# A change to a kernel

A Trainium2 kernel in raw Bass. Each change is traced through the code before it is run; then its result is given, and at the end why.

## The inputs

From the reference program:

~~~python
kernel_name = 'mk_hybrid_d1_jaxref_r8_3f8856'
~~~

The reference program's inputs, by name, type and shape:

~~~text
L0_attn_a_x: float32 [2, 1024, 128]
L0_attn_a_norm_w: float32 [128]
L0_attn_a_in_proj_w: float32 [512, 128]
L0_attn_a_conv_w: float32 [256, 1, 4]
L0_attn_a_conv_b: float32 [256]
L0_attn_a_x_proj_w: float32 [40, 256]
L0_attn_a_dt_proj_w: float32 [256, 8]
L0_attn_a_dt_proj_b: float32 [256]
L0_attn_a_A_log: float32 [256, 16]
L0_attn_a_D: float32 [256]
L0_attn_a_out_proj_w: float32 [128, 256]
L0_attn_b_norm_w: float32 [128]
L0_attn_b_in_proj_w: float32 [772, 128]
L0_attn_b_conv_w: float32 [512, 4]
L0_attn_b_conv_b: float32 [512]
L0_attn_b_dt_bias: float32 [4]
L0_attn_b_A_log: float32 [4]
L0_attn_b_D: float32 [4]
L0_attn_b_ssm_norm_w: float32 [256]
L0_attn_b_out_proj_w: float32 [128, 256]
L0_attn_b_post_norm_w: float32 [128]
L0_attn_b_gate_w: float32 [384, 128]
L0_attn_b_up_w: float32 [384, 128]
L0_attn_b_down_w: float32 [128, 384]
L0_ffn_gate_weight: float32 [8, 128]
L0_ffn_shared_gate_up: float32 [1876, 128]
L0_ffn_shared_down: float32 [128, 938]
L0_ffn_experts_gate_up: float32 [8, 1876, 128]
L0_ffn_experts_down: float32 [8, 128, 938]
~~~

## The kernel

This version passes the check below. Parts that the changes do not touch are left out, as marked.

~~~python
import itertools
from contextlib import ExitStack
import numpy as np
import concourse.bass as bass
from concourse import mybir
F32 = mybir.dt.float32
F32R = mybir.dt.float32r
I32 = mybir.dt.int32
ALU = mybir.AluOpType
ACT = mybir.ActivationFunctionType
AX = mybir.AxisListType
P = 128
BATCH, SEQ = 2, 1024
T = BATCH * SEQ
CH = 512
NCH = T // CH
DI = 256
FT = DI // P
TAPS = 4
NST = 16
RANK = 8
PADC = 4
PADDED = SEQ + PADC
EXPERTS = 8
INTER = 938
NI = 7
TAIL = INTER - NI * P
UT = 64
GU = 2 * NI * P + UT + TAIL
GW = 2 * INTER
TOP = 2
TT = T // P
TILES = NI + 1
RING = 3
GATHERS = 8
SLOT_TILES = (TOP * T + EXPERTS * (P - 1)) // P
HALVES = (INTER // 2 + 1, INTER // 2 - 1)
EW = 2 * GW + 2 * TILES * P
NPRE = (NCH - 1) * TILES
NFC = EXPERTS + TT + SLOT_TILES + EXPERTS - 1 + SLOT_TILES + 2 + P
VA_NORM, VA_CB, VA_DTB, VA_D, VA_ALOG = 0, 1, 3, 5, 7
VB_NORM, VB_POST, VB_SSM, VB_CB, VB_D = 39, 40, 41, 43, 47
VA_TAPS, VB_TAPS = 49, 57
NV = 73
class Core:
    def __init__(self, nc, ctx):
        self.nc, self.ctx = nc, ctx
    def sb(self, name, shape, dt=F32, ctx=None):
        return (ctx or self.ctx).enter_context(self.nc.sbuf_tensor(name, shape, dt))
    def twin(self, name, shape, ctx):
        with ExitStack() as brief:
            rounded = self.sb(name + "_rounded", shape, F32R, ctx=brief)
        return self.sb(name, shape, F32, ctx=ctx), rounded
    def sem(self, name, ctx=None):
        return (ctx or self.ctx).enter_context(self.nc.semaphore(name))
def cols(c):
    return slice(c * CH, (c + 1) * CH)
def load_stage(k, d):
    nc = k.nc
    k.x = k.sb("x", [P, T])
    k.xn = k.sb("xn", [P, T])
    k.vec = k.sb("vec", [P, NV])
    k.ones = k.sb("ones", [P, P])
    k.eye = k.sb("eye", [P, P])
    k.half = k.sb("half", [P, P])
    k.eps = k.sb("eps", [P, 4])
    k.ps = k.ctx.enter_context(nc.psum_tensor("ps", [P, 8, CH], F32))
    k.x_loaded = [k.sem(f"x_loaded{c}") for c in range(NCH)]
    k.vec_loaded = k.sem("vec_loaded")
    k.eye_loaded = k.sem("eye_loaded")
    k.masks = k.sb("masks", [P, 2, P])
    k.fc = k.sb("fc", [P, NFC])
    k.places = k.sb("places", [P, TOP * TT + SLOT_TILES])
    k.cent = k.sb("cent", [P, P])
    k.one = k.sb("one", [P, P])
    k.w_gate = k.sb("w_gate", [P, EXPERTS])
    k.raw_gu, k.sh_gu = k.twin("sh_gu", [P, 2, GU], k.ctx)
    k.raw_dn, k.sh_dn = k.twin("sh_dn", [P, TILES, 2, P], k.ctx)
    k.xn_rows = nc.dram_tensor("xn_rows", (1 + TOP * T, P), F32, kind="Internal").ap()
    k.token_rows = nc.dram_tensor("token_rows", ((TOP * T + SLOT_TILES * P), P), F32, kind="Internal").ap()
    k.first_row = k.sem("first_row")
    k.outputs_sent = k.sem("outputs_sent")
    k.gathered = [k.sem(f"gathered{b}") for b in range(GATHERS)]
    k.gap_zero, k.shared_loaded = k.sem("gap_zero"), k.sem("shared_loaded")
    k.shared_high, k.shared_ready = k.sem("shared_high"), k.sem("shared_ready")
    k.cent_set, k.eps_set = k.sem("cent_set"), k.sem("eps_set")
    with nc.Block() as block:
        @block.sync
        def _(sp):
            for c in range(NCH):
                sp.dma_start(k.x[:, cols(c)], d["xT"][:, cols(c)]).then_inc(k.x_loaded[c], 16)
            sp.dma_start(k.vec[:, :], d["vec"]).then_inc(k.vec_loaded, 16)
            sp.dma_start(k.eye[:, :], d["eye"]).then_inc(k.eye_loaded, 16)
            sp.dma_start(k.fc[:, :], d["fc"].partition_broadcast(P)).then_inc(k.eye_loaded, 16)
            sp.dma_start(k.places[:, :], d["places"]).then_inc(k.eye_loaded, 16)
            sp.dma_start(k.masks[:, :, :], d["masks"]).then_inc(k.eye_loaded, 16)
            sp.dma_start(k.w_gate[:, :], d["w_gateF"]).then_inc(k.eye_loaded, 16)
        @block.gpsimd
        def _(pool):
            nc.gpsimd.memset(k.one[:, :], 1.0)
            nc.gpsimd.memset(k.raw_gu[:, 1, 2 * NI * P + TAIL:2 * NI * P + UT], 0.0)\
                .then_inc(k.gap_zero, 1)
        @block.vector
        def _(dve):
            nc.vector.memset(k.ones[:, :], 1.0 / P)
            nc.vector.memset(k.half[:, :], 1.0 / DI)
            for i, eps in enumerate((1e-5, 1e-5 * 1e-5 / (1.0 + 1e-5), 1e-5 * 1e-6 / (1.0 + 1e-6), 1e-6)):
                last = nc.vector.memset(k.eps[:, i:i + 1], eps)
            last.then_inc(k.eps_set, 1)
def load_shared(k, d, sp):
    sp.wait_ge(k.gap_zero, 1)
    n = 2 * NI * P + TAIL
    sp.dma_start(k.raw_gu[:, 1, 0:n], d["gu_shared"][:, 0:n]).then_inc(k.shared_loaded, 16)
    sp.dma_start(k.raw_gu[:, 1, GU - TAIL:GU], d["gu_shared"][:, n:n + TAIL]).then_inc(k.shared_loaded, 16)
    sp.dma_start(k.raw_dn[:, :, 1, :], d["dn"][0, :, :].rearrange("(i p) m -> p i m", p=P))\
        .then_inc(k.shared_loaded, 16)
def split_shared(k, pool):
    nc = k.nc
    pool.wait_ge(k.shared_loaded, 48)
    pool.wait_ge(k.gap_zero, 1)
    for a in (0, GU // 2):
        nc.gpsimd.tensor_copy(k.sh_gu[:, 0, a:a + GU // 2], k.raw_gu[:, 1, a:a + GU // 2]).then_inc(k.shared_high, 1)
        yield
    nc.gpsimd.tensor_copy(k.sh_dn[:, :, 0, :], k.raw_dn[:, :, 1, :]).then_inc(k.shared_high, 1)
    yield
    pool.wait_ge(k.shared_high, 3)
    for a in range(0, GU, 475):
        b = min(a + 475, GU)
        nc.gpsimd.tensor_tensor(k.sh_gu[:, 1, a:b], k.raw_gu[:, 1, a:b], k.sh_gu[:, 0, a:b].bitcast(F32),
                                ALU.subtract).then_inc(k.shared_ready, 1)
        yield
    for i in (0, TILES // 2):
        j = i + TILES // 2
        nc.gpsimd.tensor_tensor(k.sh_dn[:, i:j, 1, :], k.raw_dn[:, i:j, 1, :], k.sh_dn[:, i:j, 0, :].bitcast(F32),
                                ALU.subtract).then_inc(k.shared_ready, 1)
        yield
class Norm:
    def __init__(self, k, tag, sem, sq_at, joint_at, plain_at, place, small, loaded=None):
        self.k, self.nc = k, k.nc
        self.sq_at, self.joint_at, self.plain_at, self.place, self.small, self.loaded = \
            sq_at, joint_at, plain_at, place, small, loaded
        self.centred, self.squared, self.var_ready, self.joint_log, self.plain_log, self.joint_ready, self.plain_ready, \
            self.kept, self.scaled, self.normed = [sem(f"{tag}_{n}") for n in (
                "centred squared var_ready joint_log plain_log joint_ready plain_ready kept scaled normed").split()]
    CENT, VAR = 4, 0
    def of_tensor(self, pe):
        k, nc = self.k, self.nc
        pe.wait_ge(k.cent_set, 1)
        def variance(c):
            pe.wait_ge(self.squared, c + 1)
            nc.tensor.matmul(k.ps[:, self.VAR + c, :], k.ones[:, :], self.sq_at(c), start=True, stop=True)\
                .then_inc(self.var_ready, 1)
        for c in range(NCH):
            if self.loaded is not None:
                pe.wait_ge(self.loaded[c], 16)
            nc.tensor.matmul(k.ps[:, self.CENT + c, :], k.cent[:, :], k.x[:, cols(c)], start=True, stop=True)\
                .then_inc(self.centred, 1)
        for c in range(NCH):
            variance(c)
    def of_scalar(self, act):
        k, nc = self.k, self.nc
        def square(c):
            act.wait_ge(self.centred, c + 1)
            nc.scalar.activation(self.sq_at(c), k.ps[:, self.CENT + c, :], ACT.Square).then_inc(self.squared, 1)
        nc.scalar.preload_act_table_set("natural_log")
        act.wait_ge(k.eps_set, 1)
        for c in range(NCH):
            square(c)
        for c in range(NCH):
            act.wait_ge(self.var_ready, c + 1)
            nc.scalar.activation(self.joint_at(c), k.ps[:, self.VAR + c, :], ACT.Ln, bias=self.small)\
                .then_inc(self.joint_log, 1)
# ... lines 173 to 175 left out
            act.wait_ge(self.joint_log, c + 1)
            nc.scalar.activation(self.joint_at(c), self.joint_at(c), ACT.Exp, scale=-0.5).then_inc(self.joint_ready, 1)
        for c in range(NCH):
            act.wait_ge(self.plain_log, c + 1)
            nc.scalar.activation(self.plain_at(c), self.plain_at(c), ACT.Exp, scale=-0.5).then_inc(self.plain_ready, 1)
    def keep_centred(self, dve):
        k, nc = self.k, self.nc
        for c in range(NCH):
            dve.wait_ge(self.squared, c + 1)
            nc.vector.tensor_copy(k.xn[:, cols(c)], k.ps[:, self.CENT + c, :]).then_inc(self.kept, 1)
    def scale(self, dve):
        k, nc = self.k, self.nc
        for c in range(NCH):
            dve.wait_ge(self.joint_ready, c + 1)
            nc.vector.tensor_tensor(self.place(c), k.ps[:, self.CENT + c, :], self.joint_at(c), ALU.mult)\
                .then_inc(self.scaled, 1)
    def of_pool(self, pool):
        k, nc = self.k, self.nc
        for c in range(NCH):
            pool.wait_ge(self.kept, c + 1)
            pool.wait_ge(self.plain_ready, c + 1)
            nc.gpsimd.tensor_tensor(k.xn[:, cols(c)], k.xn[:, cols(c)], self.plain_at(c), ALU.mult)\
                .then_inc(self.normed, 1)
def mixer_a_stage(k, d):
    nc, ps = k.nc, k.ps
    stage = ExitStack()
    sb = lambda name, shape, dt=F32: k.sb("a_" + name, shape, dt, ctx=stage)
    counters, spent = ExitStack(), []
    def sem(name):
        spent.append(k.sem("a_" + name, counters))
        return spent[-1]
    STEPS = NST * FT
    DEPTH = 4
    WAITING = 6
    FEED = 6
    BY_POOL = [NST + 10, 2 * NST + 5, 2 * NST + 10] + [3 * NST + n for n in (3, 6, 9, 12)]
    BY_VECTOR = [m for m in range(NST * NCH) if m not in BY_POOL]
    def fed(m):
        return len([i for i in BY_VECTOR if i <= m]), len([i for i in BY_POOL if i <= m])
    LAG = 3
    RING = 4
    w_in = sb("w_in", [P, 2 * DI])
    w_tap = sb("w_tap", [P, FT, TAPS, P])
    yz = sb("yz", [P, FT, CH])
    taps = yz[:, :, :].rearrange("p f (a m) -> p f a m", a=TAPS)
    w_x = sb("w_x", [P, FT, 40])
    w_dt = sb("w_dt", [40, DI])
    w_out = sb("w_out", [P, FT, P])
    skip = sb("skip", [P, FT, P])
    xp = sb("xp", [P, BATCH, PADDED])
    neg_a = sb("neg_a", [P, FT, NST])
    u, sz, delta, du = [sb(n, [P, FT, T]) for n in ("u", "sz", "delta", "du")]
    sel = sb("sel", [64, 32, P], F32R)
    rows = sb("rows", [64, T], F32R)
    x_rows = sb("x_rows", [40, T])
    c_rows = nc.dram_tensor("c_rows", (2 * NST, T), F32, kind="Internal").ap()
    decayed_in = sb("b_u", [P, FEED, CH])
    b_sb = sb("b_sb", [P, 2, CH])
    h = sb("h", [P, DEPTH, CH])
    hc = sb("hc", [P, WAITING, CH])
    c_sb = sb("c_sb", [P, RING, CH])
    state = sb("state", [P, STEPS])
    Y, B, O, A = 0, 2, 4, 5
    NA = 3
    w_loaded, taps_loaded, pad_zero, folded, taps_ready, skip_ready, sel_set, a_ready, first_ready, first_read, o_ready, \
        o_read, u_ready, rows_high, rows_kept, rows_done, rest_done, exp_done, log_done, delta_ready, du_ready, \
        z_ready, b_ready, rows_stored, decay_ready, bu_ready, scanned, saved, hc_ready, y_added, yz_ready, \
        x_folded, z_first, next_log, next_rstd, next_normed = [sem(n) for n in (
            "w_loaded taps_loaded pad_zero folded taps_ready skip_ready sel_set a_ready first_ready first_read o_ready "
            "o_read u_ready rows_high rows_kept rows_done rest_done exp_done log_done delta_ready du_ready "
            "z_ready b_ready rows_stored decay_ready bu_ready scanned saved hc_ready y_added yz_ready "
            "x_folded z_first next_log next_rstd next_normed").split()]
    c_loaded = [sem(f"c_loaded{i}") for i in range(RING)]
    b_loaded = [sem(f"b_loaded{i}") for i in range(2)]
    fed_by_pool = sem("fed_by_pool")
    norm = Norm(k, "na", sem, sq_at=lambda c: delta[:, 0, cols(c)], joint_at=lambda c: du[:, 0, cols(c)],
                plain_at=lambda c: du[:, 1, cols(c)],
                place=lambda c: xp[:, c // 2, PADC + (c % 2) * CH:PADC + (c % 2 + 1) * CH], small=k.eps[:, 1:2],
                loaded=k.x_loaded)
    TAPS0, TAPS1, PROJECT, XPROJ, DT0, DT1, Z0, Z1, CENTRE0, VAR0, CENTRE1, VAR1, CENTRE2, VAR2 = range(14)
    USES = [[TAPS0, TAPS1, XPROJ, DT0, DT1, Z0, Z1], [TAPS0, TAPS1, PROJECT, XPROJ, DT0, DT1, Z0, Z1],
            [TAPS0, TAPS1, PROJECT, XPROJ, DT0, DT1, Z0, Z1], [CENTRE0, VAR0, PROJECT, CENTRE1, VAR1, CENTRE2, VAR2],
            [PROJECT]]
    def use(g, what):
        return sum(len(v) for v in USES[:g]) + USES[g].index(what)
    with stage, nc.Block() as block:
        @block.sync
        def _(sp):
            sp.dma_start(yz[:, :, :].rearrange("p f c -> p (f c)"), d["tapsA"].partition_broadcast(P))\
                .then_inc(taps_loaded, 16)
            sp.dma_start(w_in[:, :], d["w_inA"]).then_inc(w_loaded, 16)
            sp.dma_start(w_x[:, :, :], d["w_xA"]).then_inc(w_loaded, 16)
            sp.dma_start(w_dt[32:40, :], d["w_dtA"]).then_inc(w_loaded, 16)
            sp.dma_start(w_out[:, :, :], d["w_outA"]).then_inc(w_loaded, 16)
            load_shared(k, d, sp)
            sp.dma_start(k.xn_rows[0:1, :], d["eye"][0:1, :]).then_inc(k.first_row, 16)
            for g in range(NCH):
                sp.wait_ge(rows_kept, g + 1)
                sp.dma_start(c_rows[:, cols(g)], x_rows[0:2 * NST, cols(g)]).then_inc(rows_stored, 16)
                sp.wait_ge(rows_stored, (g + 1) * 16)
                for n in range(NST):
                    m = g * NST + n
                    if m >= RING:
                        sp.wait_ge(hc_ready, (m - RING + 1) * FT)
                    sp.dma_start(c_sb[:, m % RING, :], c_rows[NST + n:NST + n + 1, cols(g)].partition_broadcast(P))\
                        .then_inc(c_loaded[m % RING], 16)
                    if m + 2 in BY_POOL:
                        i = BY_POOL.index(m + 2)
                        if i >= 2:
                            sp.wait_ge(fed_by_pool, i - 1)
                        sp.dma_start(b_sb[:, i % 2, :], c_rows[n + 2:n + 3, cols(g)].partition_broadcast(P))\
                            .then_inc(b_loaded[i % 2], 16)
        @block.tensor
        def _(pe):
            def convolution(c, f, bank, first=0, end=TAPS):
                b, t0 = divmod(c * CH, SEQ)
                for tap in range(first, end):
                    off = PADC + t0 - (TAPS - 1) + tap
                    last = nc.tensor.matmul(ps[:, bank, :], w_tap[:, f, tap, :], xp[:, b, off:off + CH],
                                            start=(tap == 0), stop=(tap == TAPS - 1))
                return last
            def z_of(c, f, bank):
                b, t0 = divmod(c * CH, SEQ)
                return nc.tensor.matmul(ps[:, bank, :], w_in[:, DI + f * P:DI + (f + 1) * P],
                                        xp[:, b, PADC + t0:PADC + t0 + CH], start=True, stop=True)
            def u_done(c):
                if c:
                    pe.wait_ge(u_ready, c)
                else:
                    pe.wait_ge(first_read, FT)
            def x_proj(c, bank):
                u_done(c)
                for f in range(FT):
                    last = nc.tensor.matmul(ps[0:40, bank, :], w_x[:, f, :], u[:, f, cols(c)],
                                            start=(f == 0), stop=(f == FT - 1))
                return last
            def dt_proj(c, f, bank):
                pe.wait_ge(rows_kept, c + 1)
                return nc.tensor.matmul(ps[:, bank, :], w_dt[32:40, f * P:(f + 1) * P], x_rows[32:40, cols(c)],
                                        start=True, stop=True)
            def project(g, bank):
                pe.wait_ge(yz_ready, (g + 1) * FT)
                for f in range(FT):
                    last = nc.tensor.matmul(ps[:, bank, :], w_out[:, f, :], yz[:, f, :], start=(f == 0), stop=(f == FT - 1))
                return last
            def in_turn(g, what):
                n = use(g, what)
                if n:
                    pe.wait_ge(o_read, n)
                if what in (TAPS0, TAPS1):
                    convolution(g + 1, what - TAPS0, O, 0, TAPS // 2)
                    return
                if what in (CENTRE0, CENTRE1, CENTRE2):
                    c = (what - CENTRE0) // 2
                    last = nc.tensor.matmul(ps[:, O, :], k.cent[:, :], k.x[:, cols(c)], start=True, stop=True)
                elif what in (VAR0, VAR1, VAR2):
                    c = (what - VAR0) // 2
                    last = nc.tensor.matmul(ps[:, O, :], k.ones[:, :], delta[:, 0, cols(c)], start=True, stop=True)
                elif what == PROJECT:
                    last = project(g - 1, O)
                elif what == XPROJ:
                    last = x_proj(g + 1, O)
                elif what in (DT0, DT1):
                    last = dt_proj(g + 1, what - DT0, O)
                else:
                    last = z_of(g + 1, what - Z0, O)
                last.then_inc(o_ready, 1)
            def between(g, n):
                if g + 1 < NCH:
                    if n in (0, 3):
                        in_turn(g, TAPS0 + n // 3)
# ... lines 347 to 411 left out
            in_turn(NCH, PROJECT)
        @block.scalar
        def _(act):
            def both(v, c):
                return v[:, :, cols(c)]
            def conv_bias(f):
                return k.vec[:, VA_CB + f:VA_CB + f + 1]
            def dt_bias(f):
                return k.vec[:, VA_DTB + f:VA_DTB + f + 1]
            def keep_rows(c, bank):
                nc.scalar.activation(x_rows[:, cols(c)], ps[0:40, bank, :], ACT.Copy).then_inc(rows_kept, 1)
                nc.scalar.activation(rows[0:32, cols(c)], ps[0:32, bank, :], ACT.Copy).then_inc(rows_high, 1)
            def parts(c, f, bank):
                nc.scalar.activation(du[:, f, cols(c)], ps[:, bank, :], ACT.Abs, bias=dt_bias(f)).then_inc(rest_done, 1)
                return nc.scalar.activation(delta[:, f, cols(c)], ps[:, bank, :], ACT.Relu, bias=dt_bias(f))
            def softplus_exp(c):
                act.wait_ge(rest_done, (c + 1) * FT)
                nc.scalar.activation(both(du, c), both(du, c), ACT.Exp, scale=-1.0).then_inc(exp_done, 1)
            def softplus_log(c):
                act.wait_ge(exp_done, c + 1)
                nc.scalar.activation(both(du, c), both(du, c), ACT.Ln, bias=1.0).then_inc(log_done, 1)
            def turn(g, what):
                act.wait_ge(o_ready, use(g, what) + 1)
# ... lines 435 to 535 left out
            finish_norm()
        @block.vector
        def _(dve):
            def low_rows(c, bank):
# ... lines 540 to 548 left out
            def add(g):
                dve.wait_ge(o_ready, use(g + 1, PROJECT) + 1)
                dve.wait_ge(x_folded, g + 1)
                nc.vector.tensor_tensor(k.x[:, cols(g)], k.x[:, cols(g)], ps[:, O, :], ALU.add).then_inc(o_read, 1)
# ... lines 553 to 637 left out
            add(NCH - 1)
        @block.gpsimd
        def _(pool):
            def both(v, c):
                return v[:, :, cols(c)]
            nc.gpsimd.memset(xp[:, :, 0:PADC], 0.0).then_inc(pad_zero, 1)
            norm.of_pool(pool)
            shared = split_shared(k, pool)
            def feed(m):
                g, n = divmod(m, NST)
                i = BY_POOL.index(m)
                pool.wait_ge(b_loaded[i % 2], (i // 2 + 1) * 16)
                pool.wait_ge(du_ready, g + 1)
                pool.wait_ge(scanned, m * FT - FEED + FT)
                p = m * FT % FEED
                nc.gpsimd.tensor_tensor(decayed_in[:, p:p + FT, :], du[:, :, cols(g)],
                                        b_sb[:, i % 2, :].unsqueeze(1).to_broadcast([P, FT, CH]), ALU.mult)\
                    .then_inc(fed_by_pool, 1)
            def half_sequence(g):
                for s in range(STEPS):
                    n, f = divmod(s, FT)
                    m = g * STEPS + s
                    if f == 0 and m // FT + 2 in BY_POOL:
                        feed(m // FT + 2)
                    pool.wait_ge(scanned, m + 1)
                    i = g * NST + n
                    if f == 0:
                        pool.wait_ge(c_loaded[i % RING], (i // RING + 1) * 16)
                    if m >= WAITING:
                        pool.wait_ge(y_added, m - WAITING + 1)
                    nc.gpsimd.tensor_tensor(hc[:, m % WAITING, :], h[:, s % DEPTH, :], c_sb[:, i % RING, :], ALU.mult)\
                        .then_inc(hc_ready, 1)
                    if g + 1 < NCH:
                        if s == 24:
                            pool.wait_ge(log_done, g + 2)
                            pool.wait_ge(o_read, use(g, DT1) + 1)
                            nc.gpsimd.tensor_tensor(both(delta, g + 1), both(delta, g + 1), both(du, g + 1), ALU.add)\
                                .then_inc(delta_ready, 1)
                        if s == 26:
                            pool.wait_ge(delta_ready, g + 2)
                            nc.gpsimd.tensor_tensor(both(du, g + 1), both(delta, g + 1), both(u, g + 1), ALU.mult)\
                                .then_inc(du_ready, 1)
                    if s == 14:
                        pool.wait_ge(norm.normed, g + 1)
                        nc.gpsimd.tensor_tensor(k.x[:, cols(g)], k.x[:, cols(g)], k.xn[:, cols(g)], ALU.add)\
                            .then_inc(x_folded, 1)
                    if s % 6 == 1:
                        next(shared, None)
            for g in range(NCH):
                half_sequence(g)
            for c in range(NCH - 1):
                pool.wait_ge(next_rstd, c + 1)
                nc.gpsimd.tensor_tensor(k.xn[:, cols(c)], k.xn[:, cols(c)], delta[:, 1, cols(c)], ALU.mult)\
                    .then_inc(next_normed, 1)
    return counters, spent
def ffn_stage(k, d, which, tag, cleared, ready, out=None, logs=None):
    nc, ps = k.nc, k.ps
    stage, counters = ExitStack(), ExitStack()
    sb = lambda name, shape, dt=F32: k.sb(f"{tag}_{name}", shape, dt, ctx=stage)
    spent = []
    def sems(names):
        made = [k.sem(f"{tag}_{n}", counters) for n in names.split()]
        spent.extend(made)
        return made
    raw_ring, ring = k.twin(tag + "_ring", [P, RING, EW], stage)
    x_hi, x_lo = [sb(n, [P, T], F32R) for n in ("x_hi", "x_lo")]
    prods = sb("prods", [P, 2, TILES * P])
    norm_sq, q_hi = k.twin(tag + "_q_hi", [P, 2, TILES * P], stage)
    norm_rs, q_lo = k.twin(tag + "_q_lo", [P, 2, TILES * P], stage)
    rows, lane_rows = k.twin(tag + "_rows", [P, SLOT_TILES, P], stage)
    work, rounded = k.twin(tag + "_work", [P, T], stage)
    source, back = [sb(n, [P, SLOT_TILES], I32) for n in ("source", "back")]
    share, empty = [sb(n, [P, SLOT_TILES]) for n in ("share", "empty")]
    table = sb("table", [1, 2 * SLOT_TILES + EXPERTS], I32)
    logit, prob, chosen, rank, spare, place = [sb(n, [P, TT, EXPERTS]) for n in
                                               "logit prob chosen rank spare place".split()]
    hits, hit_place = [sb(n, [P, TOP, TT, EXPERTS]) for n in ("hits", "hit_place")]
    top, den, first_max = [sb(n, [P, TT]) for n in "top den first_max".split()]
    best, weights, slot_f, tiles_below, lane = [sb(n, [P, TOP, TT]) for n in
                                                "best weights slot_f tiles_below lane".split()]
    weight_hi, weight_lo = [sb(n, [P, TOP, TT], F32R) for n in ("weight_hi", "weight_lo")]
    total, upto, keep, more = [sb(n, [P, EXPERTS, TT]) for n in "total upto keep more".split()]
    tiles, tiles_upto = [sb(n, [P, EXPERTS]) for n in ("tiles", "tiles_upto")]
    past = sb("past", [1, SLOT_TILES, EXPERTS - 1])
    found = sb("found", [1, SLOT_TILES])
    H0 = HALVES[0]
    gates = work[:, 0:2 * H0].rearrange("p (h m) -> p h m", h=2)
    cross = work[:, 2 * H0:2 * H0 + 2 * P].rearrange("p (b m) -> p b m", b=2)
    xt = rounded[:, 2 * H0 + 2 * P:2 * H0 + 6 * P].rearrange("p (v b m) -> p v b m", v=2, b=2)
    tokens = work[:, :].rearrange("p (t m) -> p t m", m=P)
    PAIRS, SLOTS = TOP * TT, SLOT_TILES + 1
    spots = ring[:, RING - 1, 0:3 * PAIRS * SLOTS].rearrange("p (b w j) -> p b w j", b=PAIRS, w=3)
    passed = raw_ring[:, RING - 1, 3 * PAIRS * SLOTS:3 * PAIRS * SLOTS + PAIRS * (SLOTS + 1)]\
        .rearrange("p (b j) -> p b j", b=PAIRS)
    lanes = lane_rows[:, 0:PAIRS, :]
    both = rows[:, 0:PAIRS, :].rearrange("p (a t) m -> p a t m", a=TOP)
    x_loaded = k.gathered
    def gathered(j):
        before = len(range(j % GATHERS, SLOT_TILES, GATHERS))
        return 16 * (j // GATHERS + 1 + which * before)
    w_loaded = sems(" ".join(f"w_loaded{b}" for b in range(RING)))
    out_loaded = sems(" ".join(f"out_loaded{g}" for g in range(NCH)))
    plain_loaded, centred, squared, var_ready, log_done, rstd_ready, normed, x_high, x_low, logits_ready, tokens_turned, \
        tokens_copied, rows_stored, step, exp_ready, chosen_ready, counts_ready, spots_ready, found_ready, \
        source_ready, share_ready, table_ready, w_high, w_ready, g_ready, gu_ready, silu_done, prod_done, high_ready, \
        low_ready, summed, x_added, rest_zero, x_turned, xt_high, xt_low, gates_ready, ups_ready, gates_silu, \
        prods_ready, prods_turned, q_high, q_low, cross_ready, outs_ready, both_ready, tokens_ready, out_added, \
        stored = sems(
            "plain_loaded centred squared var_ready log_done rstd_ready normed x_high x_low logits_ready tokens_turned "
            "tokens_copied rows_stored router_step exp_ready chosen_ready counts_ready spots_ready found_ready "
            "source_ready share_ready table_ready w_high w_ready g_ready gu_ready silu_done prod_done high_ready "
            "low_ready summed x_added rest_zero x_turned xt_high xt_low gates_ready ups_ready gates_silu "
            "prods_ready prods_turned q_high q_low cross_ready outs_ready both_ready tokens_ready out_added "
            "stored")
    sent = k.outputs_sent
    sent_before = 16 * SLOT_TILES * which
    G, R, XT = 0, 6, 5
    UPS = (2, 3, 7)
    SUMS = (4, 5, 4, 4)
    LAST = (5, 6, 5, 6)
    XB, TR, Y2 = 4, 5, 7
    NQ = NCH * TILES
    PLAIN, COUNT, FIND, SOURCES = 19, 7, 20, 22
    done = 0 if logs is not None else ready
    def pace(q):
        return 0 if q <= 3 else 5 if q < 9 else 1 if q < PLAIN else 3
    plain_dn = prods[:, 1, :].rearrange("p (i m) -> p i m", i=TILES)
    def split(n):
        return max(0, n - PLAIN)
    L = EXPERTS
    N = TT * EXPERTS
    FOUND = 3 * N
    at = L + TT
    thresholds = k.fc[:, L:at]
    numbers = k.fc[0:1, at:at + SLOT_TILES]
    ring_steps = k.fc[0:1, at + SLOT_TILES:at + SLOT_TILES + EXPERTS - 1]
    at += SLOT_TILES + EXPERTS - 1
    edges = k.fc[:, at:at + SLOTS + 1]
    lane_numbers = k.fc[:, at + SLOTS + 1:]
    def sq(c):
        return norm_sq[:, c // 2, (c % 2) * CH:(c % 2 + 1) * CH]
    def rs(c):
        if c < ready:
            return logs[:, c, :]
        return norm_rs[:, c // 2, (c % 2) * CH:(c % 2 + 1) * CH]
    def gate_at(q, m):
        return prods[0:m, 0, (q % 2) * CH:(q % 2 + 1) * CH]
    def up_at(q, m):
        return ps[0:m, UPS[q % 3], :]
    def p_at(half, q, m):
        n = (q if q < NPRE else q + 2) % 4
        return half[0:m, n // 2, (n % 2) * CH:(n % 2 + 1) * CH]
    def k_of(i):
        return P if i < NI else TAIL
    def wide(v):
        return v[:, :].unsqueeze(2).to_broadcast([P, TT, EXPERTS])
    def down_of(ring, place):
        return ring[:, place, 2 * GW:EW].rearrange("p (i h m) -> p i h m", i=TILES, h=2)
    with stage, nc.Block() as block:
        @block.sync
        def _(sp):
            def load_expert(n):
                place = (n - 1) % RING
                low, dn, done = raw_ring[:, place, GW:2 * GW], down_of(raw_ring, place), w_loaded[place]
                sp.dma_start(low[:, 0:INTER], d["gu"][n - 1, :, 0:INTER]).then_inc(done, 16)
                sp.dma_start(low[:, INTER:GW], d["gu"][n - 1, :, INTER:GW]).then_inc(done, 16)
                sp.dma_start(dn[:, :, 1, :], d["dn"][n, :, :].rearrange("(i p) m -> p i m", p=P)).then_inc(done, 16)
            sp.dma_start(plain_dn[:, :, :], d["dn"][0, :, :].rearrange("(i p) m -> p i m", p=P)).then_inc(plain_loaded, 16)
            load_expert(1)
            load_expert(2)
            for used in cleared:
                sp.sem_clear(used)
            for c in range(NCH):
                sp.wait_ge(tokens_copied, c + 1)
                for a in range(TOP):
                    r = 1 + a * T + c * CH
                    sp.dma_start(k.xn_rows[r:r + CH, :].rearrange("(t p) m -> p t m", p=P),
                                 tokens[:, 4 * c:4 * c + 4, :]).then_inc(rows_stored, 16)
            sp.wait_ge(found_ready, 1)
            load_expert(3)
            sp.wait_ge(table_ready, 1)
            for n in range(RING + 1, EXPERTS + 1):
                at = 2 * SLOT_TILES + n - RING
                first = sp.value_load(table[0:1, at:at + 1], min_val=1, max_val=SLOT_TILES)
                sp.wait_ge(summed, first + NPRE)
                load_expert(n)
            sp.wait_ge(sent, sent_before + 16 * SLOT_TILES)
            for g in range(NCH):
                for a in range(TOP):
                    r = a * T + g * CH
                    sp.dma_start(both[:, a, 4 * g:4 * g + 4, :],
                                 k.token_rows[r:r + CH, :].rearrange("(t p) m -> p t m", p=P))\
                        .then_inc(out_loaded[g], 16)
            if out is not None:
                for g in range(NCH):
                    sp.wait_ge(out_added, g + 1)
                    sp.dma_start(out[:, cols(g)], k.x[:, cols(g)]).then_inc(stored, 16)
                sp.wait_ge(stored, 16 * NCH)
        @block.gpsimd
        def _(pool):
            def split_expert(n):
                place = (n - 1) % RING
                high, low, dn = ring[:, place, 0:GW], ring[:, place, GW:2 * GW], down_of(ring, place)
                raw, raw_dn = raw_ring[:, place, GW:2 * GW], down_of(raw_ring, place)
                pool.wait_ge(w_loaded[place], 48 * ((n - 1) // RING + 1))
                nc.gpsimd.tensor_copy(high, raw).then_inc(w_high, 1)
                nc.gpsimd.tensor_copy(dn[:, :, 0, :], raw_dn[:, :, 1, :]).then_inc(w_high, 1)
                pool.wait_ge(w_high, 2 * n - 1)
                nc.gpsimd.tensor_tensor(low, raw, high.bitcast(F32), ALU.subtract)
                pool.wait_ge(w_high, 2 * n)
                nc.gpsimd.tensor_tensor(dn[:, :, 1, :], raw_dn[:, :, 1, :], dn[:, :, 0, :].bitcast(F32),
                                        ALU.subtract).then_inc(w_ready, 1)
            split_expert(1)
            pool.wait_ge(k.first_row, 16)
            pool.wait_ge(rows_stored, 16 * TOP * NCH)
            pool.wait_ge(source_ready, 1)
            for j in range(SLOT_TILES):
                if j == 4:
                    split_expert(2)
                if j == 16:
                    split_expert(3)
                if j == 28:
                    split_expert(4)
                if j >= GATHERS:
                    pool.wait_ge(x_loaded[j % GATHERS], gathered(j - GATHERS))
                nc.gpsimd.indirect_dma_start(rows[:, j, :], None, k.xn_rows,
                                             bass.IndirectOffsetOnAxis(ap=source[:, j:j + 1], axis=0))\
                    .then_inc(x_loaded[j % GATHERS], 16)
            for n in range(RING + 2, EXPERTS + 1):
                split_expert(n)
            pool.wait_ge(share_ready, 1)
            for j in range(SLOT_TILES):
                pool.wait_ge(outs_ready, j + 1)
                nc.gpsimd.indirect_dma_start(k.token_rows, bass.IndirectOffsetOnAxis(ap=back[:, j:j + 1], axis=0),
                                             rows[:, j, :], None).then_inc(sent, 16)
            for g in range(NCH):
                pool.wait_ge(out_loaded[g], 16 * TOP)
                part = slice(4 * g, 4 * g + 4)
                nc.gpsimd.tensor_tensor(both[:, 0, part, :], both[:, 0, part, :], both[:, 1, part, :], ALU.add)\
                    .then_inc(both_ready, 1)
        @block.tensor
        def _(pe):
            def centre(c):
                nc.tensor.matmul(ps[:, c, :], k.cent[:, :], k.x[:, cols(c)], start=True, stop=True)\
                    .then_inc(centred, 1)
# ... lines 883 to 903 left out
            def product(out, w_hi, w_lo, v_hi, v_lo, start, stop):
                nc.tensor.matmul(out, w_hi, v_hi, start=start, stop=False)
                nc.tensor.matmul(out, w_hi, v_lo, start=False, stop=False)
                return nc.tensor.matmul(out, w_lo, v_hi, start=False, stop=stop)
# ... lines 908 to 968 left out
            def ring_place(j):
                return pe.value_load(table[0:1, SLOT_TILES + j:SLOT_TILES + j + 1], min_val=0, max_val=RING - 1)
            def in_ring(place, a, b):
                return ring[:, bass.ds(place, 1), a:b].rearrange("p r m -> p (r m)")
# ... lines 973 to 1062 left out
            turn_rows(3)
        @block.scalar
        def _(act):
            def square(c):
                act.wait_ge(centred, c + 1 - ready)
                nc.scalar.activation(sq(c), ps[:, c, :], ACT.Square).then_inc(squared, 1)
            def log(c):
                act.wait_ge(var_ready, c + 1 - ready)
                nc.scalar.activation(rs(c), ps[:, 4 + (c - ready) % 2, :], ACT.Ln, bias=k.eps[:, 0:1]).then_inc(log_done, 1)
            def rstd(c):
                if c >= ready:
                    act.wait_ge(log_done, c + 1 - ready)
                nc.scalar.activation(rs(c), rs(c), ACT.Exp, scale=-0.5).then_inc(rstd_ready, 1)
            def split_x(c):
                if c >= done:
                    act.wait_ge(normed, c + 1 - done)
                nc.scalar.activation(x_hi[:, cols(c)], k.xn[:, cols(c)], ACT.Copy).then_inc(x_high, 1)
            def copy_tokens(c):
                act.wait_ge(tokens_turned, c + 1)
                nc.scalar.activation(tokens[:, 4 * c:4 * c + 4, :].rearrange("p t m -> p (t m)"), ps[:, XT, :], ACT.Copy)\
                    .then_inc(tokens_copied, 1)
# ... lines 1084 to 1102 left out
            def crossed(j):
                act.wait_ge(summed, NPRE + j + 1)
                nc.scalar.activation(cross[:, j % 2, :], ps[:, Y2, P:2 * P], ACT.Copy, scale=share[:, j:j + 1])\
                    .then_inc(cross_ready, 1)
# ... lines 1107 to 1136 left out
            def exponentials():
                act.wait_ge(step, 2)
                nc.scalar.activation(prob[:, :, :], logit[:, :, :], ACT.Exp).then_inc(exp_ready, 1)
# ... lines 1140 to 1161 left out
            high(NQ - 1)
        @block.vector
        def _(dve):
            count = [0]
            def then(ins):
                count[0] += 1
                ins.then_inc(step, 1)
            def settled():
                dve.wait_ge(step, count[0])
            def normalise(c):
                dve.wait_ge(rstd_ready, c + 1 - done)
                nc.vector.tensor_tensor(k.xn[:, cols(c)], k.xn[:, cols(c)] if c < ready else ps[:, c, :], rs(c), ALU.mult).then_inc(normed, 1)
            def x_rest(c):
                dve.wait_ge(x_high, c + 1)
                nc.vector.tensor_tensor(x_lo[:, cols(c)], k.xn[:, cols(c)], x_hi[:, cols(c)].bitcast(F32),
                                        ALU.subtract).then_inc(x_low, 1)
# ... lines 1178 to 1280 left out
                def pairs(v, n):
                    return v[:, :, :].rearrange("p a t -> p (a t)").unsqueeze(2).to_broadcast([P, PAIRS, n])
# ... lines 1283 to 1337 left out
            def find_sources():
                dve.wait_ge(found_ready, 1)
                V, HI, LO = [ps[:, R, FOUND + w * SLOTS:FOUND + w * SLOTS + SLOT_TILES] for w in range(3)]
# ... lines 1341 to 1445 left out
                    add(NCH - 1)
                dve.wait_ge(tokens_ready, g + 1)
                if g == NCH - 1:
                    dve.wait_ge(x_added, NCH)
                nc.vector.tensor_tensor(k.x[:, cols(g)], k.x[:, cols(g)], ps[:, LAST[g], :], ALU.add)\
                    .then_inc(out_added, 1)
    return counters, spent
def mixer_b_stage(k, d, spent, logs):
    nc, ps = k.nc, k.ps
    stage = ExitStack()
    sb = lambda name, shape, dt=F32: k.sb("b_" + name, shape, dt, ctx=stage)
    sem = lambda name: k.sem("b_" + name)
    HEADS, HD = 4, 64
    MT = 3
    WC = 3 * MT * P
    PER_SEQ = SEQ // P
    DTW = 2 * DI + 2 * P
    xs = sb("xs", [P, FT, T])
    bc, bc_rounded = k.twin("b_bc", [P, 2, T], stage)
    bT, cT = bc[:, 0, :], bc[:, 1, :]
    sz, x_split = k.twin("b_sz", [P, FT, T], stage)
    y = sb("y", [P, FT, T])
    xp = sb("xp", [P, T])
    raw_b = sb("raw_b", [P, T])
    shifted = sb("shifted", [P, 2, SEQ])
    w_in = sb("w_in", [P, DTW + HEADS])
    w_out = sb("w_out", [P, FT, P])
    head_rows = sb("head_rows", [P, 2, HEADS])
    dt, dt_log, dta, dt_end, e_end = [sb(n, [P, TT, HEADS]) for n in "dt dt_log dta dt_end e_end".split()]
    dta_hi, dta_lo = [sb(n, [P, TT, HEADS], F32R) for n in ("dta_hi", "dta_lo")]
    neg_a = sb("neg_a", [P, HEADS])
    one, later = [sb(n, [P, P], F32R) for n in ("one", "later")]
    steps_hi, steps_lo = [sb(n, [P, 2, HEADS, P], F32R) for n in ("steps_hi", "steps_lo")]
    toks = sb("toks", [P, 2, 3 * P])
    gram = sb("gram", [P, 2, P])
    mix, c_in = [sb(n, [P, 2, HEADS, P]) for n in ("mix", "c_in")]
    x_dt, x_end, state = [sb(n, [P, 2, HEADS, HD]) for n in ("x_dt", "x_end", "state")]
    kept = sb("kept", [P, HEADS, HD])
    sq = sb("sq", [P, FT, CH])
    rms = sb("rms", [P, NCH, CH])
    w_raw, w_lo = k.twin("b_w_lo", [P, WC], stage)
    w_hi = sb("w_hi", [P, WC], F32R)
    gate = sb("gate", [P, 2, CH])
    loaded, weighed, out_weighed, masks_set, raw_kept, rot_ready, rot_read, shift_ready, conv_step, pool_conv, \
        silu_done, dt_ready, dt_step, a_ready, dta_ready, ends_ready, ends_done, dt_end_ready, steps_ready, d_ready, \
        e_ready, f_ready, tr_ready, decay_ready, into_ready, toks_ready, gram_ready, mix_ready, c_in_ready, x_dt_ready, \
        x_end_ready, y_summed, ds_ready, kept_ready, state_ready, yd_ready, yz_ready, squared, ms_ready, ms_saved = \
        [sem(n) for n in (
            "loaded weighed out_weighed masks_set raw_kept rot_ready rot_read shift_ready conv_step pool_conv "
            "silu_done dt_ready dt_step a_ready dta_ready ends_ready ends_done dt_end_ready steps_ready d_ready "
            "e_ready f_ready tr_ready decay_ready into_ready toks_ready gram_ready mix_ready c_in_ready x_dt_ready "
            "x_end_ready y_summed ds_ready kept_ready state_ready yd_ready yz_ready squared ms_ready ms_saved").split()]
    raw_ready = [sem(f"raw_ready{i}") for i in range(3)]
    out_ready, log_done, rms_ready, out_scaled, res_done, x_folded, n_squared, n_ready, n_log, n_done, scaled_in, high_x, \
        low_x, mlp_loaded, mlp_weights, g_ready, u_ready, gate_done, prod_done, high_ready, \
        low_ready, tile_summed, x_added, next_ready, next_read = [sem("m_" + n) for n in (
            "out_ready log_done rms_ready out_scaled res_done x_folded n_squared n_ready n_log n_done scaled_in high_x "
            "low_x mlp_loaded mlp_weights g_ready u_ready gate_done prod_done high_ready "
            "low_ready tile_summed x_added next_ready next_read").split()]
    norm = Norm(k, "nb", sem, sq_at=lambda c: bc[:, 1, cols(c)], joint_at=lambda c: y[:, 0, cols(c)],
                plain_at=lambda c: y[:, 1, cols(c)], place=lambda c: xp[:, cols(c)], small=k.eps[:, 2:3])
    CHANNELS = (3, 0, 1)
    RAW_BANK = (0, 2, 6)
    ROT = 4
    Y, S, M, D, F, E, TR = 0, 2, 3, 4, 5, 6, 7
    OUT, N, G, O = 4, 0, 4, 0
    U = (6, 7, 3)
    NEXT = 2
    ITEMS = NCH + 1 + NCH * FT
    NQ = NCH * MT
    def conv_of(j):
        return xs[:, j, :] if j < 2 else bT if j == 2 else cT
    def tap(j, shift):
        a = VB_TAPS + j * TAPS + TAPS - 1 - shift
        return k.vec[:, a:a + 1]
    def raw_at(i):
        return ps[:, RAW_BANK[i]:RAW_BANK[i] + 2, :].rearrange("p b m -> p (b m)")
    def read_by_act(n):
        return n + 1 if n < NCH else n
    def x_hi(c):
        return x_split[:, 0, cols(c)]
    def x_lo(c):
        return x_split[:, 1, cols(c)]
    def p_at(part, q):
        return bc_rounded[:, part, (q % 4) * CH:(q % 4 + 1) * CH]
    with stage, nc.Block() as block:
        @block.sync
        def _(sp):
            sp.dma_start(w_in[:, :], d["w_inB"]).then_inc(loaded, 16)
            sp.dma_start(head_rows[:, :, :].rearrange("p a b -> p (a b)"), d["headsB"].partition_broadcast(P))\
                .then_inc(loaded, 16)
            sp.dma_start(w_out[:, :, :], d["w_outB"]).then_inc(loaded, 16)
            sp.dma_start(w_raw[:, 0:2 * MT * P], d["w_guB"]).then_inc(mlp_loaded, 16)
            sp.dma_start(w_raw[:, 2 * MT * P:], d["w_dnB"]).then_inc(mlp_loaded, 16)
            for used in spent:
                sp.sem_clear(used)
        @block.tensor
        def _(pe):
            def channel(i, b):
                for half in range(2):
                    c = 2 * b + half
                    a = DI + CHANNELS[i] * P
                    if b:
                        pe.wait_ge(conv_step, (i + 1) * TAPS)
                    pe.wait_ge(norm.scaled, NCH if i == 2 else c + 1)
                    nc.tensor.matmul(ps[:, RAW_BANK[i] + half, :], w_in[:, a:a + P], xp[:, cols(c)],
                                     start=True, stop=True).then_inc(raw_ready[i], 1)
            def rotate(n):
                bank = ROT + n % 2
                if n >= 2:
                    if n - 2 == NCH:
                        pe.wait_ge(dt_step, 1)
                    else:
                        pe.wait_ge(rot_read, read_by_act(n - 2))
                if n == NCH:
                    pe.wait_ge(norm.scaled, NCH)
                    for t in range(TT):
                        last = nc.tensor.matmul(ps[:, bank, t * HEADS:(t + 1) * HEADS], xp[:, t * P:(t + 1) * P],
                                                w_in[:, DTW:], start=True, stop=True)
                    last.then_inc(dt_ready, 1)
                    return
                if n < NCH:
                    c, a = n, DI + 2 * P
                else:
                    c, f = divmod(n - NCH - 1, FT)
                    a = f * P
                pe.wait_ge(norm.scaled, c + 1)
                nc.tensor.matmul(ps[:, bank, :], w_in[:, a:a + P], xp[:, cols(c)], start=True, stop=True)\
                    .then_inc(rot_ready, 1)
            def ends():
                pe.wait_ge(dta_ready, 3)
                pe.wait_ge(masks_set, 2)
                pe.wait_ge(conv_step, 2 * len(CHANNELS) * TAPS)
                for i, which in enumerate((one, later)):
                    out = ps[:, M, i * TT * HEADS:(i + 1) * TT * HEADS]
                    nc.tensor.matmul(out, which[:, :], dta_hi[:, :, :].rearrange("p t h -> p (t h)"),
                                     start=True, stop=False)
                    nc.tensor.matmul(out, which[:, :], dta_lo[:, :, :].rearrange("p t h -> p (t h)"),
                                     start=False, stop=True).then_inc(ends_ready, 1)
            def of_steps(out, which, c):
                nc.tensor.matmul(out, which, steps_hi[:, c % 2, :, :].rearrange("p h i -> p (h i)"),
                                 start=True, stop=False)
                return nc.tensor.matmul(out, which, steps_lo[:, c % 2, :, :].rearrange("p h i -> p (h i)"),
                                        start=False, stop=True)
            def chunk_inputs(c):
                ts = slice(c * P, (c + 1) * P)
                if c % PER_SEQ == 0:
                    pe.wait_ge(silu_done, 4 * (c // PER_SEQ + 1))
                if c >= 1:
                    pe.wait_ge(gram_ready, c)
                nc.tensor.matmul(ps[:, F, 0:P], bT[:, ts], cT[:, ts], start=True, stop=True).then_inc(f_ready, 1)
                pe.wait_ge(steps_ready, 2 * c + 2)
                if c >= 1:
                    pe.wait_ge(mix_ready, c)
                of_steps(ps[:, D, :], later[:, :], c).then_inc(d_ready, 1)
                if c >= 1:
                    pe.wait_ge(toks_ready, c)
                    pe.wait_ge(x_end_ready, c)
                nc.tensor.transpose(ps[:, TR, 0:P], xs[:, 0, ts], k.eye[:, :])
                nc.tensor.transpose(ps[:, TR, P:2 * P], xs[:, 1, ts], k.eye[:, :])
                nc.tensor.transpose(ps[:, TR, 2 * P:3 * P], bT[:, ts], k.eye[:, :]).then_inc(tr_ready, 1)
                if c >= 1:
                    pe.wait_ge(c_in_ready, c)
                of_steps(ps[:, E, :], one[:, :], c).then_inc(e_ready, 1)
            def chunk_outputs(c):
                if c % 4 == 0 and c:
                    pe.wait_ge(yz_ready, c // 4 * FT)
                pe.wait_ge(x_dt_ready, c + 1)
                pe.wait_ge(mix_ready, c + 1)
                pe.wait_ge(c_in_ready, c + 1)
                pe.wait_ge(state_ready, c + 1)
# ... lines 1617 to 1716 left out
            down(NQ - 1)
        @block.scalar
        def _(act):
            def keep_raw(c):
# ... lines 1721 to 1744 left out
            def flat(v):
                return v[:, :, :].rearrange("p t h -> p (t h)")
# ... lines 1747 to 1767 left out
            def save(g):
                act.wait_ge(ms_ready, g + 1)
                nc.scalar.activation(rms[:, g, :], ps[:, M, :], ACT.Copy).then_inc(ms_saved, 1)
            def high_of_x(c):
                act.wait_ge(scaled_in, c + 1)
                nc.scalar.activation(x_hi(c), xp[:, cols(c)], ACT.Copy).then_inc(high_x, 1)
# ... lines 1774 to 1783 left out
            def keep_next(c):
                act.wait_ge(next_ready, 2 * c + 2)
                nc.scalar.activation(logs[:, c, :], ps[:, NEXT, :], ACT.Copy).then_inc(next_read, 1)
# ... lines 1787 to 1841 left out
            def log_n(c):
                act.wait_ge(n_ready, c + 1)
                nc.scalar.activation(raw_b[:, cols(c)], ps[:, N + c, :], ACT.Ln, bias=k.eps[:, 3:4]).then_inc(n_log, 1)
# ... lines 1845 to 1874 left out
            nc.scalar.activation(logs[:, :, :], logs[:, :, :], ACT.Ln, bias=k.eps[:, 0:1])
        @block.gpsimd
        def _(pool):
            def convolve(b):
                at = slice(b * SEQ, (b + 1) * SEQ)
                out = bT[:, at]
                pool.wait_ge(raw_kept, 2 * b + 2)
                for s in range(1, TAPS):
                    n = b * (TAPS - 1) + s - 1
                    pool.wait_ge(shift_ready, n + 1)
                    if s > 1:
                        pool.wait_ge(pool_conv, n)
                    nc.gpsimd.tensor_tensor(out[:, s:], out[:, s:], shifted[:, n % 2, 0:SEQ - s], ALU.add)\
                        .then_inc(pool_conv, 1)
            def make_steps(c):
                if c >= 2:
                    pool.wait_ge(e_ready, c - 1)
                for steps, part in ((steps_hi, dta_hi), (steps_lo, dta_lo)):
                    nc.gpsimd.tensor_tensor(steps[:, c % 2, :, :],
                                            k.masks[:, 0, :].unsqueeze(1).to_broadcast([P, HEADS, P]),
                                            part[:, c, :].bitcast(F32).unsqueeze(2).to_broadcast([P, HEADS, P]),
                                            ALU.mult).then_inc(steps_ready, 1)
            nc.gpsimd.memset(one[:, :].bitcast(F32), 1.0).then_inc(masks_set, 1)
            nc.gpsimd.tensor_copy(later[:, :], k.masks[:, 1, :]).then_inc(masks_set, 1)
            pool.wait_ge(loaded, 48)
            for f in range(FT):
                nc.gpsimd.tensor_scalar(w_out[:, f, :], w_out[:, f, :], k.vec[:, VB_SSM + f:VB_SSM + f + 1], None,
                                        ALU.mult).then_inc(out_weighed, 1)
            pool.wait_ge(mlp_loaded, 32)
            nc.gpsimd.tensor_scalar(w_raw[:, 0:2 * MT * P], w_raw[:, 0:2 * MT * P], k.vec[:, VB_POST:VB_POST + 1], None,
                                    ALU.mult).then_inc(mlp_weights, 1)
            pool.wait_ge(mlp_weights, 1)
            nc.gpsimd.tensor_copy(w_hi[:, :], w_raw[:, :]).then_inc(mlp_weights, 1)
            pool.wait_ge(mlp_weights, 2)
            nc.gpsimd.tensor_tensor(w_lo[:, :], w_raw[:, :], w_hi[:, :].bitcast(F32), ALU.subtract).then_inc(mlp_weights, 1)
            norm.of_pool(pool)
            convolve(0)
            convolve(1)
            pool.wait_ge(dta_ready, 3)
            make_steps(0)
            for c in range(TT):
                if c + 1 < TT:
                    make_steps(c + 1)
                if c >= 2:
                    pool.wait_ge(y_summed, c - 1)
                pool.wait_ge(toks_ready, c + 1)
                nc.gpsimd.tensor_tensor(x_dt[:, c % 2, :, :],
                                        toks[:, c % 2, 0:2 * P].rearrange("p (h q) -> p h q", h=HEADS),
                                        dt[:, c, :].unsqueeze(2).to_broadcast([P, HEADS, HD]), ALU.mult)\
                    .then_inc(x_dt_ready, 1)
            for c in range(NCH):
                pool.wait_ge(res_done, c + 1)
                nc.gpsimd.tensor_tensor(k.x[:, cols(c)], k.x[:, cols(c)], k.xn[:, cols(c)], ALU.add).then_inc(x_folded, 1)
        @block.vector
        def _(dve):
            def convolve(i, b):
# ... lines 1931 to 2008 left out
            def low_of_x(c):
                dve.wait_ge(high_x, c + 1)
                nc.vector.tensor_tensor(x_lo(c), xp[:, cols(c)], x_hi(c).bitcast(F32), ALU.subtract).then_inc(low_x, 1)
# ... lines 2012 to 2050 left out
            def scale_in(c):
                dve.wait_ge(n_done, c + 1)
                nc.vector.tensor_tensor(xp[:, cols(c)], k.xn[:, cols(c)], raw_b[:, cols(c)], ALU.mult).then_inc(scaled_in, 1)
# ... lines 2054 to 2072 left out
def build(nc, d, out):
    ctx = ExitStack()
    with ctx:
        k = Core(nc, ctx)
        load_stage(k, d)
# ... lines 2078 to 2133 left out
def kernel(**inputs):
    import concourse.bacc as bacc
    from concourse.bass_utils import run_bass_kernel_spmd
    nc = bacc.Bacc("TRN2", target_bir_lowering=False, num_devices=1)
    arrays = layout(inputs)
    d = {n: nc.dram_tensor("in_" + n, v.shape, mybir.dt.from_np(v.dtype), kind="ExternalInput").ap()
         for n, v in arrays.items()}
    out = nc.dram_tensor("out", (P, T), F32, kind="ExternalOutput").ap()
# ... lines 2142 to 2145 left out
~~~

## The check

Each version is built for the chip and then run in the instruction-level simulator with its race detector on. The run must end, and the outputs must be finite and agree with the reference within bounds. A version can fail by a data race, a semaphore race, a deadlock, NaN or inf, wrong values, a read of memory that it has not written, or a refusal by the build. The simulator fills memory that was never written with NaN and refuses most reads of bytes that still belong to an earlier tile.

## Change 1, to the kernel above

~~~diff
--- before.py
+++ after.py
@@ -84,7 +84,7 @@
     k.gap_zero, k.shared_loaded = k.sem("gap_zero"), k.sem("shared_loaded")
     k.shared_high, k.shared_ready = k.sem("shared_high"), k.sem("shared_ready")
     k.cent_set, k.eps_set = k.sem("cent_set"), k.sem("eps_set")
-    with nc.Block() as block:
+    with nc.Block(no_gpsimd_drain=True) as block:
         @block.sync
         def _(sp):
             for c in range(NCH):
@@ -258,7 +258,7 @@
             [PROJECT]]
     def use(g, what):
         return sum(len(v) for v in USES[:g]) + USES[g].index(what)
-    with stage, nc.Block() as block:
+    with stage, nc.Block(no_gpsimd_drain=True) as block:
         @block.sync
         def _(sp):
             sp.dma_start(yz[:, :, :].rearrange("p f c -> p (f c)"), d["tapsA"].partition_broadcast(P))\
@@ -793,7 +793,7 @@
         return v[:, :].unsqueeze(2).to_broadcast([P, TT, EXPERTS])
     def down_of(ring, place):
         return ring[:, place, 2 * GW:EW].rearrange("p (i h m) -> p i h m", i=TILES, h=2)
-    with stage, nc.Block() as block:
+    with stage, nc.Block(no_gpsimd_drain=True) as block:
         @block.sync
         def _(sp):
             def load_expert(n):
@@ -1528,7 +1528,7 @@
         return x_split[:, 1, cols(c)]
     def p_at(part, q):
         return bc_rounded[:, part, (q % 4) * CH:(q % 4 + 1) * CH]
-    with stage, nc.Block() as block:
+    with stage, nc.Block(no_gpsimd_drain=True) as block:
         @block.sync
         def _(sp):
             sp.dma_start(w_in[:, :], d["w_inB"]).then_inc(loaded, 16)
~~~

### Trace

1. Hunks, in order.
 - Hunk 1: the load stage's `nc.Block()` gains `no_gpsimd_drain=True`. Its Pool body writes `k.one` and the gap in `k.raw_gu`, with `gap_zero`.
 - Hunk 2: the same for mixer A. Its Pool body writes `xp` padding, `k.xn`, `k.x`, `hc`, `delta`, `du`, the shared splits and `next_normed`.
 - Hunk 3: the same for `ffn_stage`, used by every call. Its Pool body has the expert splits, the indirect DMAs and `both`.
 - Hunk 4: the same for mixer B. Its Pool body has `steps_hi`, `steps_lo`, `x_dt`, `w_out`, `w_lo` and `k.x`.
 - No shape, bank, address, wait or increment in any body moves.

2. Meaning of the flag. By its name it drops a Pool drain at block exit; the other engines keep theirs. The Trainium skill (PSUM page) says that a semaphore increment on a sequencer instruction can fire while an engine instruction is in flight, and that a drain waits for the engine to go idle. The question is therefore which Pool work of each block lacks a semaphore wait. Whether the closing barrier still holds Pool by other means is builder behaviour, and the skill does not say.

3. Load block. The memset of the gap increments `gap_zero`. The loads of `raw_gu` follow `sp.wait_ge(k.gap_zero, 1)`, and `split_shared` waits on it too. The gap is closed.
 `k.one` carries no increment, and it is the Pool instruction before the gap memset. No printed line reads `k.one`, and its readers are left out. In the FFN, products run only after later Pool results such as `w_ready`, but that is no printed proof for this buffer.

4. Mixer A, early and middle Pool work. With g=0, s=0, `hc_ready` becomes 1; `y_added` guards reuse from m=6. At m=127 the last product increments `hc_ready` to 128. The final `yz` and `project` depend on the last sums, so the scan is consumed inside the block.
 `x_folded` reaches 4 at s=14 of g=3, and `add(3)` waits for 4. `delta_ready` and `du_ready` feed the later half-sequences.
 The shared split makes 3 copies, then ceil(GU/475) pieces, then 2. GU = 1792+64+42 = 1898, giving 4 pieces and 9 yields in all. Offers at s=1,7,13,19,25,31 over four g make 24, so all finish well before the tail. `shared_ready` ends at 6 and is a persistent counter.

5. Mixer A tail. Pool runs c=0,1,2: wait `next_rstd` c+1, multiply `k.xn[:, cols(c)]` by `delta[:, 1, cols(c)]`, increment `next_normed`. Does anything wait for 3?
 In the next block `split_x(c)` waits on `normed` only for `c >= done`. With `logs` None, `done` is `ready`, so for the early chunks Activation reads `k.xn` with no local wait. The SP loop `for used in cleared: sp.sem_clear(used)` may also clear `next_normed`.
 Both lean on either the block boundary or a wait in left-out lines of mixer A. `finish_norm` and the vector's tail are left out. This is the riskiest place, and it stays open.

6. Stage memory. `delta` is freed at `stage` exit, and the FFN puts `ring` and other tensors there. SP issues `load_expert(1)` at once. If the last multiply were in flight, its read of `delta[:, 1, ...]` could overlap a new write. This has the same dependence as step 5.

7. FFN block. The last Pool compute is `both_ready` 4. The tensor engine turns the rows and the vector waits `tokens_ready, g + 1` before `out_added`, so by dataflow `both` is consumed; the exact PE wait is left out.
 Gathers: each `x_loaded` slot is counted through `gathered(j)`. Scatters: SP waits `sent_before + 16 * SLOT_TILES`. SLOT_TILES = (4096+1016)//128 = 39, so 624 covers all 39. No SWDGE transfer outlives the block unless its count is unawaited. The expert splits end in `w_ready`, and the low copy without an increment is followed on the same queue by the down split.

8. Mixer B. The final Pool adds increment `x_folded` to 4 on `k.x`. The MLP's `x_added` comes after them by name; its wait is left out. `steps_ready`, `x_dt_ready`, `out_weighed` and `mlp_weights` feed products inside the block: `pe.wait_ge(steps_ready, 2 * c + 2)` gives 32 at c=15. The Ln on `logs` without an increment is on Activation, whose drain is not named by the flag.

9. Legality. The diff adds no operand or buffer, so space, PSUM and dtype are unchanged. No wait is added, so no cycle can form.

10. Weighing. DMA traffic is closed by counts, and most Pool compute is consumed by semaphores. The riskiest access is Activation's early read of `k.xn` after `next_normed`, along with the clear of that counter. No printed line closes it on its own: it rests on the block-end barrier or a left-out wait. If it were open, a data race on `k.xn` would come first. Since no printed line proves the barrier lets Pool compute escape, the forecast leans narrowly to a pass.

Verdict before the run: it passes the check (chance of passing: 60 in 100).

### Result

The version failed with a data race.

~~~text
RaceCondition: Single-core race (core 0)
READ(xn) without proper synchronization with prior op WRITE(xn) which is Pool instruction #167, but this READ is only synchronized with Pool instructions through #166.
Prior Instruction I-2767 :  PL TensorTensor wait:S[a_next_rstd]>=1 out=[dt.float32@xn_set:[[2048, 128], [1, 512]]] in=[dt.float32@xn_set:[[2048, 128], [1, 512]], dt.float32@a_delta_set+2048:[[4096, 128], [1, 512]]] op=AluOpType.mult  update:S[a_next_normed]++1
Current Instruction I-3332 :  PE Matmult out=[dt.float32@ps_set+3072:[[4096, 128], [1, 8]]] in=[dt.float32@w_gate_set:[[8, 128], [1, 8]], dt.float32@xn_set:[[2048, 128], [1, 128]]] start_tensor_calc=True stop_tensor_calc=True tile_size=(128, 128) tile_position=(0, 0) 
~~~

## Trying a fix

Step 5 found this: I-2767 is its c=0 multiply (`a_next_rstd` at 1), Pool #167, and I-3332 is a PE reader of `xn`, synchronized only through #166. Hunk 2 dropped the covering drain; a wait for `next_normed` 3 inside mixer A can replace it, also covering step 6.

~~~diff
--- before.py
+++ after.py
@@ -286,4 +286,5 @@
                         sp.dma_start(b_sb[:, i % 2, :], c_rows[n + 2:n + 3, cols(g)].partition_broadcast(P))\
                             .then_inc(b_loaded[i % 2], 16)
+            sp.wait_ge(next_normed, NCH - 1)
         @block.tensor
         def _(pe):
~~~

SP now ends mixer A only after all three tail multiplies have completed, and the block barrier passes that on before any FFN read, reuse of `delta` or clear of the counter. The count is exactly `NCH - 1`, and the multiplies need nothing from SP after its last load, so no cycle appears. All four flags stay. The remaining risk is a Pool result in the FFN or mixer B whose consumer is left out; dataflow makes that unlikely. Chance of passing: 85 in 100.

The patched version passed the check.

The run confirms that SP's wait for `next_normed` 3 before mixer A's closing barrier orders the tail multiplies, though the patched version was not run on a chip. It cures the fault with all four flags kept, and gives up only the freedom to leave mixer A with those multiplies in flight. The forecast's "dataflow makes that unlikely" guessed at left-out consumers. The run met no such fault. That no cycle appears rested on left-out lines too, those that raise `next_rstd`; the run ended, so none was met.

## Why change 1 failed

The rule comes from the PSUM page of the Trainium skill: a sequencer signal is no completion signal, while an increment attached to an engine instruction fires when that instruction completes, and a drain waits for an idle engine. Mixer A's tail had such increments, but by the message no wait on them covered the PE's read of `xn`, so only the Pool drain had protected that read.

On a chip the order is equally missing, so stale `xn` is possible; how often timing would expose it was not run.

The trace in hindsight. Step 10 went wrong. Steps 5 and 6 had found the tail and its increments without a printed waiter, and step 2 had stated that a drain is what waits for idleness. Step 10 then took "no printed line proves the barrier lets Pool compute escape" as grounds for a pass, so an unclosed read was weighed as if closed.

Steps 5 and 10 put Activation's `split_x` read first; the reported reader is the PE matmul with `w_gate`, against the tail's c=0 write. The counts in step 4 (4 pieces, 9 yields, 24 offers) hold.

Steps 5 and 6 also suspected the `sem_clear(used)` of the spent counter and reuse of `delta`'s bytes. Neither was reported. In the patched version SP's wait and the closing barrier stand before both.

To carry over. When a change drops the Pool drain at a block's end, take that block's last Pool instructions and find what orders them before each later access to those bytes: for instance a wait on their increments by the accessing engine, a chain of waits that leads to it, or a wait by one engine or an explicit Pool drain ahead of the block's closing barrier. A suspicion left with no closing line stays open and is no ground for a pass.
